# A change to a kernel

A Trainium2 kernel in Tile for eight cores. Each change is traced through the code before it is run; then its result is given, and at the end why.

## The inputs

From the reference program:

~~~python
kernel_name = 'mk_seq_preln_d1_jaxref_r4_206d28'
~~~

The reference program's inputs, by name, type and shape, before any split over the cores:

~~~text
L0_attn_x: bfloat16 [8, 1024, 256]
L0_attn_Wqkv: bfloat16 [256, 768]
L0_attn_Wo: bfloat16 [256, 256]
L0_attn_bo: bfloat16 [256]
L0_ffn_cn_w1: bfloat16 [256, 256]
L0_ffn_cn_b1: bfloat16 [256]
L0_ffn_cn_w2: bfloat16 [256, 128]
L0_ffn_cn_b2: bfloat16 [128]
L0_ffn_cn_w3: bfloat16 [128, 64]
L0_ffn_cn_b3: bfloat16 [64]
L0_ffn_cn_w4: bfloat16 [64, 1]
L0_ffn_cn_b4: bfloat16 [1]
L0_ffn_gc_w1: bfloat16 [256, 128]
L0_ffn_gc_b1: bfloat16 [128]
L0_ffn_gc_w2: bfloat16 [128, 64]
L0_ffn_gc_b2: bfloat16 [64]
L0_ffn_gc_w3: bfloat16 [64, 1]
L0_ffn_gc_b3: bfloat16 [1]
L0_ffn_adaptive_range: bfloat16 [1]
~~~

## The kernel

This version passes the check below.

~~~python
from contextlib import ExitStack
import ml_dtypes
import numpy as np
from concourse import mybir
from concourse.kernels.custom_comms.mesh import tile_mesh_allgather_device
BF = mybir.dt.bfloat16
F32 = mybir.dt.float32
ACT = mybir.ActivationFunctionType
ALU = mybir.AluOpType
T, C, H, D = 1024, 256, 16, 16
G = 4
EPS = 1e-5
def input_shard_spec():
    return {"L0_attn_x": (("core_a", "core_b", "hbm"), None, None)}
def _constants():
    half = D // 2
    inv = 1.0 / 10000.0 ** (np.arange(half, dtype=np.float64) / half)
    ang = np.arange(T, dtype=np.float64)[None, :] * inv[:, None]
    cos = np.repeat(np.cos(ang), 2, axis=0)
    sin = np.repeat(np.sin(ang), 2, axis=0)
    sin[0::2] *= -1.0
    trig = np.tile(np.concatenate([cos, sin], axis=0), (4, 1))
    fold = np.zeros((128, 128))
    for r in range(128):
        for c in range(128):
            if r // 32 == c // 32 and r % 16 == c % 16:
                fold[r, c] = 1.0
    bf = ml_dtypes.bfloat16
    return trig.astype(bf), fold.astype(bf), np.eye(128).astype(bf)
def kernel(tc, ins, outs):
    nc = tc.nc
    out = outs[0]
    trig_np, fold_np, eye_np = _constants()
    trig_d = nc.inline_tensor(trig_np, name="c_trig")
    fold_d = nc.inline_tensor(fold_np, name="c_fold")
    eye_d = nc.inline_tensor(eye_np, name="c_eye")
    I = {k.replace("L0_", ""): v for k, v in ins.items()}
    with (
        tc.sbuf_pool(name="const", bufs=1) as cp,
        tc.sbuf_pool(name="work", bufs=3) as wp,
        tc.psum_pool(name="ps", bufs=1) as pp,
        ExitStack() as stack,
    ):
        sp = stack.enter_context(tc.psum_pool(name="scores", bufs=3))
        nc.scalar.preload_act_table_set("natural_log_exp_and_others")
        xv = I["attn_x"][0].rearrange("(t p) c -> p t c", p=128)
        x = cp.tile([128, 8, C], BF, name="x")
        nc.sync.dma_start(out=x[:, 0:4, :], in_=xv[:, 0:4, :])
        wqkv = cp.tile([128, 2, 768], BF, name="wqkv")
        nc.scalar.dma_start(out=wqkv[:], in_=I["attn_Wqkv"][:, :].rearrange("(k p) n -> p k n", p=128))
        eye = cp.tile([128, 128], BF, name="eye")
        nc.sync.dma_start(out=eye[:], in_=eye_d[:, :])
        trig = cp.tile([128, T], BF, name="trig")
        nc.scalar.dma_start(out=trig[:], in_=trig_d[:, :])
        fold = cp.tile([128, 128], BF, name="fold")
        nc.sync.dma_start(out=fold[:], in_=fold_d[:, :])
        nc.sync.dma_start(out=x[:, 4:8, :], in_=xv[:, 4:8, :])
        def load(key, shape, view):
            t = cp.tile(shape, BF, name="w_" + key)
            nc.sync.dma_start(out=t[:], in_=view)
            return t
        wo = load("wo", [128, 2, C], I["attn_Wo"][:, :].rearrange("(k p) n -> p k n", p=128))
        w1 = load("w1", [128, 2, C], I["ffn_cn_w1"][:, :].rearrange("(k p) n -> p k n", p=128))
        w2 = load("w2", [128, 2, 128], I["ffn_cn_w2"][:, :].rearrange("(k p) n -> p k n", p=128))
        w3 = load("w3", [128, 64], I["ffn_cn_w3"][:, :])
        w4 = cp.tile([128, 2], BF, name="w4")
        nc.gpsimd.memset(w4[:], 0.0)
        b3 = cp.tile([128, 1], BF, name="b3")
        for j in range(2):
            nc.sync.dma_start(out=w4[64 * j : 64 * j + 64, j : j + 1], in_=I["ffn_cn_w4"][:, :])
            nc.sync.dma_start(
                out=b3[64 * j : 64 * j + 64, :], in_=I["ffn_cn_b3"][:].rearrange("(p o) -> p o", o=1)
            )
        b1 = load("b1", [128, 2], I["ffn_cn_b1"][:].rearrange("(k p) -> p k", p=128))
        b2 = load("b2", [128, 1], I["ffn_cn_b2"][:].rearrange("(p o) -> p o", o=1))
        b4 = load("b4", [128, 1], I["ffn_cn_b4"][:].partition_broadcast(128))
        g1 = load("g1", [128, 2, 128], I["ffn_gc_w1"][:, :].rearrange("(k p) n -> p k n", p=128))
        g2 = load("g2", [128, 64], I["ffn_gc_w2"][:, :])
        g3 = load("g3", [64, 1], I["ffn_gc_w3"][:, :])
        gb1 = load("gb1", [128, 1], I["ffn_gc_b1"][:].rearrange("(p o) -> p o", o=1))
        gb2 = load("gb2", [64, 1], I["ffn_gc_b2"][:].rearrange("(p o) -> p o", o=1))
        gb3 = load("gb3", [128, 1], I["ffn_gc_b3"][:].partition_broadcast(128))
        ar = load("ar", [128, 1], I["ffn_adaptive_range"][:].partition_broadcast(128))
        bo = load("bo", [128, C], I["attn_bo"][:].partition_broadcast(128))
        wq = cp.tile([128, 2, H, 32], BF, name="wq")
        wk = cp.tile([128, 2, H, 32], BF, name="wk")
        for dst, off, eng in ((wk, 256, nc.vector), (wq, 0, nc.gpsimd)):
            src = wqkv[:, :, off : off + 256]
            for k in range(2):
                s4 = src[:, k, :].rearrange("p (h d) -> p h d", d=16)
                eng.tensor_copy(dst[:, k, :, 0:16], s4)
                s5 = src[:, k, :].rearrange("p (h i two) -> p h i two", i=8, two=2)
                d5 = dst[:, k, :, 16:32].rearrange("p h (i two) -> p h i two", two=2)
                eng.tensor_copy(d5[:, :, :, 0], s5[:, :, :, 1])
                eng.tensor_copy(d5[:, :, :, 1], s5[:, :, :, 0])
        V = cp.tile([128, 8, H, 32], BF, name="V")
        nc.gpsimd.memset(V[:, :, :, 16:32], 1.0)
        xn = cp.tile([128, 8, C], BF, name="xn")
        xnT = cp.tile([128, 2, T], BF, name="xnT")
        Qa = cp.tile([128, G, T], BF, name="Qa")
        Ka = cp.tile([128, G, T], BF, name="Ka")
        Kr = cp.tile([128, G, T], BF, name="Kr")
        On = cp.tile([128, 8, C], BF, name="On")
        OT = cp.tile([128, 2, T], BF, name="OT")
        xb = cp.tile([128, 8, C], F32, name="xb")
        x1 = cp.tile([128, 8, C], F32, name="x1")
        x0 = cp.tile([128, 8, C], BF, name="x0")
        x0T = cp.tile([128, 2, T], BF, name="x0T")
        j0 = cp.tile([128, 8, C], BF, name="j0")
        AB = cp.tile([128, 8, 2 * C], BF, name="AB")
        ones = cp.tile([128, 1], BF, name="ones")
        nc.gpsimd.memset(ones[:], 1.0 / T)
        eps = cp.tile([128, 1], F32, name="eps")
        nc.gpsimd.memset(eps[:], EPS)
        vcopy = nc.vector.tensor_copy
        def ln_stats(src, t0, n):
            mv = wp.tile([128, n, 2], F32, name="bnmv", bufs=3)
            for i in range(n):
                st = wp.tile([128, 6], F32, name="bnst", bufs=3)
                nc.vector.bn_stats(st[:], src[:, t0 + i, :])
                nc.vector.bn_aggr(mv[:, i, :], st[:])
            return mv
        def ln_apply(src, dst, t0, n, mv):
            r = wp.tile([128, n], F32, name="rstd", bufs=3)
            nc.scalar.activation(r[:], mv[:, :, 1], ACT.Ln, bias=eps[:])
            nc.scalar.activation(r[:], r[:], ACT.Exp, scale=-0.5)
            for i in range(n):
                nc.vector.tensor_scalar(
                    dst[:, t0 + i, :], src[:, t0 + i, :], mv[:, i, 0:1], r[:, i : i + 1], ALU.subtract, ALU.mult
                )
        def misc(shape, dt, name):
            return pp.tile(shape, dt, name=name, tag="misc", bufs=1)
        def transposes(src, dstT, t0, n, eng):
            ps = misc([128, 2, n, 128], BF, "tp")
            for i in range(n):
                for k in range(2):
                    nc.tensor.transpose(ps[:, k, i, :], src[:, t0 + i, k * 128 : (k + 1) * 128], eye[:])
            eng(dstT[:, :, t0 * 128 : (t0 + n) * 128], ps[:].rearrange("p k a b -> p k (a b)"))
        def project(w, dst, g, qt, ps):
            sl = slice(qt * 512, (qt + 1) * 512)
            for k in range(2):
                nc.tensor.matmul(
                    ps, w[:, k, 4 * g : 4 * g + 4, :].rearrange("p h d -> p (h d)"), xnT[:, k, sl],
                    start=(k == 0), stop=(k == 1),
                )
            nc.vector.tensor_tensor(dst[:, g, sl], ps, trig[:, sl], ALU.mult)
        def folded(g, qt, ps, eng):
            sl = slice(qt * 512, (qt + 1) * 512)
            nc.tensor.matmul(ps, fold[:], Ka[:, g, sl], start=True, stop=True)
            eng(Kr[:, g, sl], ps)
        def values(t, n, ps, eng):
            for j in range(n):
                for k in range(2):
                    nc.tensor.matmul(
                        ps[:, j, :], xnT[:, k, (t + j) * 128 : (t + j + 1) * 128], wqkv[:, k, 512:768],
                        start=(k == 0), stop=(k == 1),
                    )
            eng(V[:, t : t + n, :, 0:16], ps.rearrange("p j (h d) -> p j h d", d=16))
        def f_q(g, qt):
            return lambda: project(wq, Qa, g, qt, misc([128, 512], F32, "qp")[:])
        def f_k(g, qt):
            return lambda: project(wk, Ka, g, qt, misc([128, 512], F32, "kp")[:])
        def f_fold(g, qt):
            return lambda: folded(g, qt, misc([128, 512], F32, "kfp")[:], vcopy)
        def f_v(t):
            return lambda: values(t, 2, misc([128, 2, C], F32, "vp")[:], vcopy)
        def units(qt):
            d = 4 * qt
            u = [[(kb, 0, 512, 0)] for kb in range(d)]
            return u + [[(d, 0, 512, 0)], [(d + 1, 128, 384, 0), (d + 3, 384, 128, 384)], [(d + 2, 256, 256, 0)]]
        steps = [(g, qt, u, i) for g in range(G) for qt in range(2) for i, u in enumerate(units(qt))]
        Ps, Os = {}, {}
        def scores(s, pair):
            g, qt, unit, _ = steps[s]
            S = sp.tile([128, 2, 512], F32, name="S", tag="S", bufs=3)
            P = wp.tile([128, 2, 512], BF, name="P", bufs=8)
            Ps[s, pair] = P
            for kb, c0, w, off in unit:
                for j in range(2):
                    r = 32 * (2 * pair + j)
                    nc.tensor.matmul(
                        S[:, j, off : off + w],
                        Kr[r : r + 32, g, kb * 128 : (kb + 1) * 128],
                        Qa[r : r + 32, g, qt * 512 + c0 : qt * 512 + 512],
                        start=True, stop=True, skip_group_check=True,
                    )
            width = sum(u[2] for u in unit)
            nc.scalar.activation(P[:, :, 0:width], S[:, :, 0:width], ACT.Exp, scale=D**-0.5)
            for kb, c0, w, off in unit:
                if kb >= 4 * qt:
                    blk = P[:, :, off : off + 128]
                    nc.gpsimd.affine_select(
                        blk, blk, pattern=[[0, 2], [1, 128]], compare_op=ALU.is_ge, fill=0.0,
                        base=0, channel_multiplier=-1,
                    )
        def weighted(s):
            g, qt, unit, i = steps[s]
            if i == 0:
                Os[g, qt] = pp.tile([128, 512], F32, name="O", tag="O", bufs=1)
            O = Os[g, qt]
            n = len(units(qt))
            for kb, c0, w, off in unit:
                for pair in range(2):
                    P = Ps[s, pair]
                    for j in range(2):
                        h = 2 * pair + j
                        nc.tensor.matmul(
                            O[32 * h : 32 * h + 32, c0:512], V[:, kb, 4 * g + h, :], P[:, j, off : off + w],
                            start=(i == 0), stop=(i == n - 1), skip_group_check=True,
                            tile_position=(0, 32 * h),
                        )
            return i == n - 1
        def normalize(g, t, osb, n):
            ps = misc([128, n, 4, 32], BF, "ot")
            for i in range(n):
                nc.tensor.transpose(
                    ps[:, i, :, :].rearrange("p h d -> p (h d)"), osb[:, i * 128 : (i + 1) * 128], eye[:]
                )
            rec = wp.tile([128, n, 4, 1], F32, name="rec", bufs=2)
            nc.vector.reciprocal(rec[:], ps[:, :, :, 16:17])
            nc.vector.tensor_tensor(
                On[:, t : t + n, 64 * g : 64 * g + 64].rearrange("p t (h d) -> p t h d", d=16),
                ps[:, :, :, 0:16], rec[:].to_broadcast([128, n, 4, 16]), ALU.mult,
            )
        def flip(k, t, n, eng):
            ps = misc([128, n, 128], BF, "flip")
            for i in range(n):
                nc.tensor.transpose(ps[:, i, :], On[:, t + i, k * 128 : (k + 1) * 128], eye[:])
            eng(OT[:, k, t * 128 : (t + n) * 128], ps[:].rearrange("p a b -> p (a b)"))
        def finish_group(g, qt):
            osb = wp.tile([128, 512], BF, name="osb", bufs=2)
            vcopy(osb[:], Os[g, qt][:])
            queue.insert(0, (None, lambda: normalize(g, 4 * qt, osb, 4)))
            if g % 2:
                queue.insert(2, (None, lambda: flip(g // 2, 4 * qt, 4, vcopy)))
        def out_proj(t, ks, dst):
            ps = misc([128, 2, C], F32, "yp")
            for j in range(2):
                for k in ks:
                    nc.tensor.matmul(
                        ps[:, j, :], OT[:, k, (t + j) * 128 : (t + j + 1) * 128], wo[:, k, :],
                        start=(k == ks[0]), stop=(k == ks[-1]),
                    )
            nc.vector.tensor_tensor(dst[:, t : t + 2, :], ps[:], xb[:, t : t + 2, :], ALU.add)
        def twist(t):
            q = [x0[:, t : t + 2, 64 * m : 64 * m + 64] for m in range(4)]
            z = [j0[:, t : t + 2, 64 * m : 64 * m + 64] for m in range(4)]
            nc.gpsimd.tensor_copy(z[0], q[2])
            nc.gpsimd.tensor_scalar(z[1], q[3], -1.0, None, ALU.mult)
            nc.gpsimd.tensor_scalar(z[2], q[0], -1.0, None, ALU.mult)
            nc.gpsimd.tensor_copy(z[3], q[1])
        def f_ab(t, eng):
            def go():
                ps = misc([128, 2 * C], F32, "abp")
                for k in range(2):
                    nc.tensor.matmul(
                        ps[:], x0T[:, k, t * 128 : (t + 1) * 128], wAB[:, k, :], start=(k == 0), stop=(k == 1)
                    )
                eng(AB[:, t, :], ps[:])
            return go
        gparts = []
        def gsum(t0):
            ps = misc([128, 2], F32, "gm")
            for t in range(t0, t0 + 4):
                for k in range(2):
                    nc.tensor.matmul(
                        ps[:, k : k + 1], x0[:, t, k * 128 : (k + 1) * 128], ones[:],
                        start=(t == t0 and k == 0), stop=(t == t0 + 3), skip_group_check=True,
                    )
            s = cp.tile([128, 2], F32, name=f"gs{t0}")
            nc.vector.tensor_copy(s[:], ps[:])
            gparts.append(s)
        mvs = {}
        def f_post0():
            def stats(t):
                out_proj(t, [0, 1], x1)
                mvs[t] = ln_stats(x1, t, 2)
            def apply(t):
                ln_apply(x1, x0, t, 2, mvs[t])
                twist(t)
            fs = [lambda: stats(0), lambda: stats(2), lambda: out_proj(4, [0], xb), lambda: apply(0)]
            fs += [lambda: out_proj(6, [0], xb), lambda: apply(2)]
            fs += [lambda: transposes(x0, x0T, 0, 4, vcopy), lambda: gsum(0)]
            return fs + [f_ab(t, vcopy) for t in range(4)]
        mv = ln_stats(x, 0, 4)
        ln_apply(x, xn, 0, 4, mv)
        transposes(xn, xnT, 0, 4, nc.scalar.copy)
        ps = sp.tile([128, 2, 512], F32, name="kq0", tag="S", bufs=3)
        project(wk, Ka, 0, 0, ps[:, 0, :])
        project(wq, Qa, 0, 0, ps[:, 1, :])
        ps = sp.tile([128, 4, C], F32, name="v0", tag="S", bufs=3)
        folded(0, 0, misc([128, 512], F32, "kf0")[:], nc.scalar.copy)
        values(0, 4, ps[:], nc.scalar.copy)
        mv = ln_stats(x, 4, 4)
        ln_apply(x, xn, 4, 4, mv)
        sgn = cp.tile([128, 1], F32, name="sgn")
        nc.gpsimd.memset(sgn[0:64, :], 1.0)
        nc.gpsimd.memset(sgn[64:128, :], -1.0)
        wAB = cp.tile([128, 2, 2 * C], BF, name="wAB")
        for k in range(2):
            nc.gpsimd.tensor_copy(wAB[:, k, 0:C], w1[:, k, :])
        nc.gpsimd.tensor_scalar(wAB[:, 0, C:], w1[:, 1, :], sgn[:], -1.0, ALU.mult, ALU.mult)
        nc.gpsimd.tensor_scalar(wAB[:, 1, C:], w1[:, 0, :], sgn[:], None, ALU.mult)
        for t in range(8):
            nc.gpsimd.tensor_tensor(xb[:, t, :], x[:, t, :], bo[:], ALU.add)
        queue = [("X", lambda: transposes(xn, xnT, 4, 4, vcopy)), (("Q", 0, 1), f_q(0, 1))]
        queue += [(("K", 0, 1), f_k(0, 1)), (("K", 0, 1), f_fold(0, 1)), (("V", 1), f_v(4)), (("V", 1), f_v(6))]
        for g in range(1, G):
            for qt in range(2):
                queue += [(("K", g, qt), f_k(g, qt)), (("Q", g, qt), f_q(g, qt)), (("K", g, qt), f_fold(g, qt))]
        def pop():
            if queue:
                queue.pop(0)[1]()
        def need(key):
            while any(k == key for k, _ in queue):
                pop()
        def ready(s):
            g, qt, unit, i = steps[s]
            need(("Q", g, qt))
            if unit[0][0] >= 4 * qt:
                need(("K", g, qt))
        N = len(steps)
        with tc.manual_schedule(engines={mybir.EngineType.PE, mybir.EngineType.Activation}):
            scores(0, 0)
            scores(0, 1)
            for s in range(N + 1):
                if s + 1 < N:
                    ready(s + 1)
                    scores(s + 1, 0)
                    scores(s + 1, 1)
                if s >= 1:
                    g, qt, unit, _ = steps[s - 1]
                    if qt == 1 and unit[0][0] >= 4:
                        need(("V", 1))
                    if weighted(s - 1):
                        if (g, qt) != (G - 1, 1):
                            finish_group(g, qt)
                        if (g, qt) == (G - 1, 0):
                            queue += [(None, f) for f in f_post0()]
                if s < N:
                    pop()
                    if s < 3 or s >= N - 7:
                        pop()
            while queue:
                pop()
            g, qt = G - 1, 1
            osb = wp.tile([128, 512], BF, name="osb", bufs=2)
            for c0 in (0, 256):
                vcopy(osb[:, c0 : c0 + 256], Os[g, qt][:, c0 : c0 + 256])
            for t in (4, 6):
                normalize(g, t, osb[:, (t - 4) * 128 : (t - 2) * 128], 2)
            for t in (4, 6):
                flip(1, t, 2, nc.scalar.copy)
            for t in (4, 6):
                out_proj(t, [1], x1)
                mvs[t] = ln_stats(x1, t, 2)
            for t in (4, 6):
                ln_apply(x1, x0, t, 2, mvs[t])
            nc.scalar.preload_act_table_set("gelu_and_others")
            for t in (4, 6):
                transposes(x0, x0T, t, 2, nc.scalar.copy)
                twist(t)
            gsum(4)
        stack.close()
        fp = stack.enter_context(tc.psum_pool(name="ffn", bufs=3, reuse_waits="tile"))
        g3r = cp.tile([64, 128], BF, name="g3r")
        nc.gpsimd.tensor_copy(g3r[:], g3[:].to_broadcast([64, 128]))
        b4h = cp.tile([128, 1], F32, name="b4h")
        nc.gpsimd.tensor_scalar(b4h[:], b4[:], 0.5, None, ALU.mult)
        gb3h = cp.tile([128, 1], F32, name="gb3h")
        nc.gpsimd.tensor_scalar(gb3h[:], gb3[:], 0.5, None, ALU.mult)
        c3 = cp.tile([128, 1], F32, name="c3")
        nc.gpsimd.tensor_scalar(c3[:], ar[:], 0.3, None, ALU.mult)
        c7 = cp.tile([128, 1], F32, name="c7")
        nc.gpsimd.tensor_scalar(c7[:], ar[:], 0.7, None, ALU.mult)
        mine = cp.tile([128, 8, C], BF, name="mine")
        cA = cp.tile([128, 1], F32, name="cA")
        state = {}
        def global_net():
            gm = wp.tile([128, 2], BF, name="gmean")
            nc.vector.tensor_tensor(gm[:], gparts[0][:], gparts[1][:], ALU.add)
            ps = misc([128, 1], F32, "gh1")
            for k in range(2):
                nc.tensor.matmul(ps[:], g1[:, k, :], gm[:, k : k + 1], start=(k == 0), stop=(k == 1))
            gh1 = wp.tile([128, 1], BF, name="gh1s")
            nc.scalar.activation(gh1[:], ps[:], ACT.Gelu, bias=gb1[:])
            ps = misc([64, 1], F32, "gh2")
            nc.tensor.matmul(ps[:], g2[:], gh1[:], start=True, stop=True)
            gh2 = wp.tile([64, 1], BF, name="gh2s")
            nc.scalar.activation(gh2[:], ps[:], ACT.Gelu, bias=gb2[:])
            ps = misc([128, 1], F32, "gh3")
            nc.tensor.matmul(ps[:], g3r[:], gh2[:], start=True, stop=True)
            thg = wp.tile([128, 1], F32, name="thg")
            nc.scalar.activation(thg[:], ps[:], ACT.Tanh, bias=gb3h[:], scale=0.5)
            nc.vector.tensor_scalar(cA[:], thg[:], c7[:], 0.1, ALU.mult, ALU.add)
        def net(c, cyc):
            sl = slice(c * 256, (c + 1) * 256)
            ps = fp.tile([128, 2, 256], F32, name="h1p", tag="h1", bufs=3)
            h1 = wp.tile([128, 2, 256], BF, name="h1", bufs=4)
            for m in range(2):
                if cyc == 0:
                    for k in range(2):
                        nc.tensor.matmul(
                            ps[:, m, :], w1[:, k, m * 128 : (m + 1) * 128], x0T[:, k, sl], start=(k == 0), stop=(k == 1)
                        )
                else:
                    for i in range(2):
                        dst = ps[:, m, i * 128 : (i + 1) * 128]
                        da, db = state[c, "diag"][i]
                        nc.tensor.matmul(
                            dst, AB[:, 2 * c + i, m * 128 : (m + 1) * 128], da, start=True, stop=False,
                            skip_group_check=True,
                        )
                        nc.tensor.matmul(
                            dst, AB[:, 2 * c + i, C + m * 128 : C + (m + 1) * 128], db, start=False, stop=True,
                            skip_group_check=True,
                        )
                nc.scalar.activation(h1[:, m, :], ps[:, m, :], ACT.Gelu, bias=b1[:, m : m + 1])
            ps = fp.tile([128, 512], F32, name="hz", tag="hz", bufs=3)
            for k in range(2):
                nc.tensor.matmul(ps[:, 0:256], w2[:, k, :], h1[:, k, :], start=(k == 0), stop=(k == 1))
            h2 = wp.tile([128, 256], BF, name="h2", bufs=4)
            nc.scalar.activation(h2[:], ps[:, 0:256], ACT.Gelu, bias=b2[:])
            for i in range(2):
                nc.tensor.matmul(
                    ps[64 * i : 64 * i + 64, 256:384], w3[:], h2[:, i * 128 : (i + 1) * 128], start=True, stop=True,
                    skip_group_check=True, tile_position=(0, 64 * i),
                )
            h3 = wp.tile([128, 128], BF, name="h3", bufs=4)
            nc.scalar.activation(h3[:], ps[:, 256:384], ACT.Gelu, bias=b3[:])
            nc.tensor.matmul(ps[:, 384:386], h3[:], w4[:], start=True, stop=True, skip_group_check=True)
            th = wp.tile([128, 2], F32, name="th", bufs=8)
            nc.scalar.activation(th[:], ps[:, 384:386], ACT.Tanh, bias=b4h[:], scale=0.5)
            state[c, "th"] = th
        def small(name):
            return wp.tile([128, 2], F32, name=name, bufs=8)
        def update(c, cyc):
            cn = small("cn")
            nc.vector.tensor_scalar(cn[:], state[c, "th"][:], c3[:], cA[:], ALU.mult, ALU.add)
            if cyc == 0:
                a, b = None, cn
            else:
                a0, b0 = state[c, "ab"]
                a, b, t = small("a"), small("b"), small("t")
                nc.vector.tensor_tensor(t[:], cn[:], b0[:], ALU.mult)
                if a0 is None:
                    nc.vector.tensor_tensor(b[:], cn[:], b0[:], ALU.add)
                    nc.vector.tensor_scalar(a[:], t[:], -1.0, 1.0, ALU.mult, ALU.add)
                else:
                    nc.vector.tensor_tensor(a[:], a0[:], t[:], ALU.subtract)
                    nc.vector.tensor_tensor(t[:], cn[:], a0[:], ALU.mult)
                    nc.vector.tensor_tensor(b[:], b0[:], t[:], ALU.add)
            state[c, "ab"] = (a, b)
            if cyc < 2:
                ds = []
                for i in range(2):
                    dd = []
                    for v in (a, b):
                        if v is None:
                            dd.append(eye[:])
                            continue
                        d = wp.tile([128, 128], BF, name="diag", bufs=16)
                        nc.vector.tensor_scalar(d[:], eye[:], v[:, i : i + 1], None, ALU.mult)
                        dd.append(d[:])
                    ds.append(dd)
                state[c, "diag"] = ds
            else:
                for i in range(2):
                    t = 2 * c + i
                    t1 = wp.tile([128, C], F32, name="t1")
                    nc.vector.scalar_tensor_tensor(
                        t1[:], x0[:, t, :], a[:, i : i + 1], x1[:, t, :], ALU.mult, ALU.add
                    )
                    nc.vector.scalar_tensor_tensor(
                        mine[:, t, :], j0[:, t, :], b[:, i : i + 1], t1[:], ALU.mult, ALU.add
                    )
        net(0, 0)
        net(1, 0)
        global_net()
        for cyc in range(3):
            for c in range(4):
                if cyc or c > 1:
                    net(c, cyc)
                if cyc == 0 and c == 2:
                    for t in range(4, 8):
                        f_ab(t, vcopy)()
                update(c, cyc)
        every = cp.tile([128, 8, 8 * C], BF, name="every")
        tile_mesh_allgather_device(
            tc, every[:], mine[:].rearrange("p t c -> p (t c)"), "R p f -> S p R f", replica_groups=[list(range(8))]
        )
        for r in range(8):
            eng = nc.sync if r % 2 else nc.scalar
            eng.dma_start(
                out=out[r].rearrange("(t p) c -> p t c", p=128),
                in_=every[:, r, :].rearrange("p (t c) -> p t c", c=C),
            )
~~~

## The check

Each version is built for the chip and then run in the instruction-level simulator with its race detector on. The run must end, and the outputs must be finite and agree with the reference within bounds. A version can fail by a data race, a semaphore race, a deadlock, NaN or inf, wrong values, a read of memory that it has not written, or a refusal by the build. The simulator fills memory that was never written with NaN and refuses most reads of bytes that still belong to an earlier tile. Tile gives a tile its slot at its first write; tiles of one tag take their slots in the order in which the code first writes them, while other ready work may be reordered; a deadlock over slots is found when the kernel is built.

## Change 1, to the kernel above

~~~diff
--- before.py
+++ after.py
@@ -84,15 +84,14 @@
         bo = load("bo", [128, C], I["attn_bo"][:].partition_broadcast(128))
         wq = cp.tile([128, 2, H, 32], BF, name="wq")
         wk = cp.tile([128, 2, H, 32], BF, name="wk")
-        for dst, off, eng in ((wk, 256, nc.vector), (wq, 0, nc.gpsimd)):
+        for dst, off, copy in ((wk, 256, nc.scalar.copy), (wq, 0, nc.gpsimd.tensor_copy)):
             src = wqkv[:, :, off : off + 256]
             for k in range(2):
-                s4 = src[:, k, :].rearrange("p (h d) -> p h d", d=16)
-                eng.tensor_copy(dst[:, k, :, 0:16], s4)
+                copy(dst[:, k, :, 0:16], src[:, k, :].rearrange("p (h d) -> p h d", d=16))
                 s5 = src[:, k, :].rearrange("p (h i two) -> p h i two", i=8, two=2)
                 d5 = dst[:, k, :, 16:32].rearrange("p h (i two) -> p h i two", two=2)
-                eng.tensor_copy(d5[:, :, :, 0], s5[:, :, :, 1])
-                eng.tensor_copy(d5[:, :, :, 1], s5[:, :, :, 0])
+                copy(d5[:, :, :, 0], s5[:, :, :, 1])
+                copy(d5[:, :, :, 1], s5[:, :, :, 0])
         V = cp.tile([128, 8, H, 32], BF, name="V")
         nc.gpsimd.memset(V[:, :, :, 16:32], 1.0)
         xn = cp.tile([128, 8, C], BF, name="xn")
@@ -128,8 +127,27 @@
                 nc.vector.tensor_scalar(
                     dst[:, t0 + i, :], src[:, t0 + i, :], mv[:, i, 0:1], r[:, i : i + 1], ALU.subtract, ALU.mult
                 )
+        misc_from = [(pp, "misc", 1)]
+        I32 = mybir.dt.int32
+        def ln_newton(src, dst, t0, n, mv):
+            v = wp.tile([128, n], F32, name="nv", bufs=3)
+            nc.vector.tensor_scalar(v[:], mv[:, :, 1], EPS, None, ALU.add)
+            y = wp.tile([128, n], F32, name="ny", bufs=3)
+            nc.vector.tensor_scalar(y[:].bitcast(I32), v[:].bitcast(I32), 1, None, ALU.logical_shift_right)
+            nc.vector.tensor_scalar(y[:].bitcast(I32), y[:].bitcast(I32), -1, 0x5F3759DF, ALU.mult, ALU.add)
+            t = wp.tile([128, n], F32, name="nt", bufs=3)
+            for _ in range(3):
+                nc.vector.tensor_tensor(t[:], y[:], y[:], ALU.mult)
+                nc.vector.tensor_tensor(t[:], t[:], v[:], ALU.mult)
+                nc.vector.tensor_scalar(t[:], t[:], -0.5, 1.5, ALU.mult, ALU.add)
+                nc.vector.tensor_tensor(y[:], y[:], t[:], ALU.mult)
+            for i in range(n):
+                nc.vector.tensor_scalar(
+                    dst[:, t0 + i, :], src[:, t0 + i, :], mv[:, i, 0:1], y[:, i : i + 1], ALU.subtract, ALU.mult
+                )
         def misc(shape, dt, name):
-            return pp.tile(shape, dt, name=name, tag="misc", bufs=1)
+            pool, tag, bufs = misc_from[0]
+            return pool.tile(shape, dt, name=name, tag=tag, bufs=bufs)
         def transposes(src, dstT, t0, n, eng):
             ps = misc([128, 2, n, 128], BF, "tp")
             for i in range(n):
@@ -168,7 +186,8 @@
             d = 4 * qt
             u = [[(kb, 0, 512, 0)] for kb in range(d)]
             return u + [[(d, 0, 512, 0)], [(d + 1, 128, 384, 0), (d + 3, 384, 128, 384)], [(d + 2, 256, 256, 0)]]
-        steps = [(g, qt, u, i) for g in range(G) for qt in range(2) for i, u in enumerate(units(qt))]
+        order = [(0, 0), (1, 0), (0, 1), (2, 0), (3, 0), (1, 1), (2, 1), (3, 1)]
+        steps = [(g, qt, u, i) for g, qt in order for i, u in enumerate(units(qt))]
         Ps, Os = {}, {}
         def scores(s, pair):
             g, qt, unit, _ = steps[s]
@@ -278,21 +297,18 @@
             def apply(t):
                 ln_apply(x1, x0, t, 2, mvs[t])
                 twist(t)
-            fs = [lambda: stats(0), lambda: stats(2), lambda: out_proj(4, [0], xb), lambda: apply(0)]
-            fs += [lambda: out_proj(6, [0], xb), lambda: apply(2)]
+            fs = [lambda: stats(0), lambda: stats(2), lambda: apply(0), lambda: apply(2)]
             fs += [lambda: transposes(x0, x0T, 0, 4, vcopy), lambda: gsum(0)]
             return fs + [f_ab(t, vcopy) for t in range(4)]
-        mv = ln_stats(x, 0, 4)
-        ln_apply(x, xn, 0, 4, mv)
+        for t in (0, 2):
+            ln_apply(x, xn, t, 2, ln_stats(x, t, 2))
         transposes(xn, xnT, 0, 4, nc.scalar.copy)
         ps = sp.tile([128, 2, 512], F32, name="kq0", tag="S", bufs=3)
         project(wk, Ka, 0, 0, ps[:, 0, :])
         project(wq, Qa, 0, 0, ps[:, 1, :])
-        ps = sp.tile([128, 4, C], F32, name="v0", tag="S", bufs=3)
         folded(0, 0, misc([128, 512], F32, "kf0")[:], nc.scalar.copy)
-        values(0, 4, ps[:], nc.scalar.copy)
-        mv = ln_stats(x, 4, 4)
-        ln_apply(x, xn, 4, 4, mv)
+        for t in (4, 6):
+            ln_apply(x, xn, t, 2, ln_stats(x, t, 2))
         sgn = cp.tile([128, 1], F32, name="sgn")
         nc.gpsimd.memset(sgn[0:64, :], 1.0)
         nc.gpsimd.memset(sgn[64:128, :], -1.0)
@@ -303,66 +319,6 @@
         nc.gpsimd.tensor_scalar(wAB[:, 1, C:], w1[:, 0, :], sgn[:], None, ALU.mult)
         for t in range(8):
             nc.gpsimd.tensor_tensor(xb[:, t, :], x[:, t, :], bo[:], ALU.add)
-        queue = [("X", lambda: transposes(xn, xnT, 4, 4, vcopy)), (("Q", 0, 1), f_q(0, 1))]
-        queue += [(("K", 0, 1), f_k(0, 1)), (("K", 0, 1), f_fold(0, 1)), (("V", 1), f_v(4)), (("V", 1), f_v(6))]
-        for g in range(1, G):
-            for qt in range(2):
-                queue += [(("K", g, qt), f_k(g, qt)), (("Q", g, qt), f_q(g, qt)), (("K", g, qt), f_fold(g, qt))]
-        def pop():
-            if queue:
-                queue.pop(0)[1]()
-        def need(key):
-            while any(k == key for k, _ in queue):
-                pop()
-        def ready(s):
-            g, qt, unit, i = steps[s]
-            need(("Q", g, qt))
-            if unit[0][0] >= 4 * qt:
-                need(("K", g, qt))
-        N = len(steps)
-        with tc.manual_schedule(engines={mybir.EngineType.PE, mybir.EngineType.Activation}):
-            scores(0, 0)
-            scores(0, 1)
-            for s in range(N + 1):
-                if s + 1 < N:
-                    ready(s + 1)
-                    scores(s + 1, 0)
-                    scores(s + 1, 1)
-                if s >= 1:
-                    g, qt, unit, _ = steps[s - 1]
-                    if qt == 1 and unit[0][0] >= 4:
-                        need(("V", 1))
-                    if weighted(s - 1):
-                        if (g, qt) != (G - 1, 1):
-                            finish_group(g, qt)
-                        if (g, qt) == (G - 1, 0):
-                            queue += [(None, f) for f in f_post0()]
-                if s < N:
-                    pop()
-                    if s < 3 or s >= N - 7:
-                        pop()
-            while queue:
-                pop()
-            g, qt = G - 1, 1
-            osb = wp.tile([128, 512], BF, name="osb", bufs=2)
-            for c0 in (0, 256):
-                vcopy(osb[:, c0 : c0 + 256], Os[g, qt][:, c0 : c0 + 256])
-            for t in (4, 6):
-                normalize(g, t, osb[:, (t - 4) * 128 : (t - 2) * 128], 2)
-            for t in (4, 6):
-                flip(1, t, 2, nc.scalar.copy)
-            for t in (4, 6):
-                out_proj(t, [1], x1)
-                mvs[t] = ln_stats(x1, t, 2)
-            for t in (4, 6):
-                ln_apply(x1, x0, t, 2, mvs[t])
-            nc.scalar.preload_act_table_set("gelu_and_others")
-            for t in (4, 6):
-                transposes(x0, x0T, t, 2, nc.scalar.copy)
-                twist(t)
-            gsum(4)
-        stack.close()
-        fp = stack.enter_context(tc.psum_pool(name="ffn", bufs=3, reuse_waits="tile"))
         g3r = cp.tile([64, 128], BF, name="g3r")
         nc.gpsimd.tensor_copy(g3r[:], g3[:].to_broadcast([64, 128]))
         b4h = cp.tile([128, 1], F32, name="b4h")
@@ -375,7 +331,6 @@
         nc.gpsimd.tensor_scalar(c7[:], ar[:], 0.7, None, ALU.mult)
         mine = cp.tile([128, 8, C], BF, name="mine")
         cA = cp.tile([128, 1], F32, name="cA")
-        state = {}
         def global_net():
             gm = wp.tile([128, 2], BF, name="gmean")
             nc.vector.tensor_tensor(gm[:], gparts[0][:], gparts[1][:], ALU.add)
@@ -394,97 +349,195 @@
             nc.scalar.activation(thg[:], ps[:], ACT.Tanh, bias=gb3h[:], scale=0.5)
             nc.vector.tensor_scalar(cA[:], thg[:], c7[:], 0.1, ALU.mult, ALU.add)
         def net(c, cyc):
-            sl = slice(c * 256, (c + 1) * 256)
-            ps = fp.tile([128, 2, 256], F32, name="h1p", tag="h1", bufs=3)
-            h1 = wp.tile([128, 2, 256], BF, name="h1", bufs=4)
+            t0 = 4 * c
+            sl = slice(c * 512, (c + 1) * 512)
+            h1 = wp.tile([128, 2, 512], BF, name="h1", bufs=3)
             for m in range(2):
+                ps = fp.tile([128, 512], F32, name="h1p", tag="f", bufs=6)
                 if cyc == 0:
                     for k in range(2):
                         nc.tensor.matmul(
-                            ps[:, m, :], w1[:, k, m * 128 : (m + 1) * 128], x0T[:, k, sl], start=(k == 0), stop=(k == 1)
+                            ps[:], w1[:, k, m * 128 : (m + 1) * 128], x0T[:, k, sl], start=(k == 0), stop=(k == 1)
                         )
                 else:
-                    for i in range(2):
-                        dst = ps[:, m, i * 128 : (i + 1) * 128]
-                        da, db = state[c, "diag"][i]
-                        nc.tensor.matmul(
-                            dst, AB[:, 2 * c + i, m * 128 : (m + 1) * 128], da, start=True, stop=False,
-                            skip_group_check=True,
-                        )
-                        nc.tensor.matmul(
-                            dst, AB[:, 2 * c + i, C + m * 128 : C + (m + 1) * 128], db, start=False, stop=True,
-                            skip_group_check=True,
-                        )
-                nc.scalar.activation(h1[:, m, :], ps[:, m, :], ACT.Gelu, bias=b1[:, m : m + 1])
-            ps = fp.tile([128, 512], F32, name="hz", tag="hz", bufs=3)
+                    for i in range(4):
+                        for q, d in enumerate(state[c, "diag"][i]):
+                            nc.tensor.matmul(
+                                ps[:, i * 128 : (i + 1) * 128],
+                                AB[:, t0 + i, q * C + m * 128 : q * C + (m + 1) * 128], d,
+                                start=(q == 0), stop=(q == 1), skip_group_check=True,
+                            )
+                nc.scalar.activation(h1[:, m, :], ps[:], ACT.Gelu, bias=b1[:, m : m + 1])
+            yield
+            ps = fp.tile([128, 512], F32, name="h2p", tag="f", bufs=6)
             for k in range(2):
-                nc.tensor.matmul(ps[:, 0:256], w2[:, k, :], h1[:, k, :], start=(k == 0), stop=(k == 1))
-            h2 = wp.tile([128, 256], BF, name="h2", bufs=4)
-            nc.scalar.activation(h2[:], ps[:, 0:256], ACT.Gelu, bias=b2[:])
+                nc.tensor.matmul(ps[:], w2[:, k, :], h1[:, k, :], start=(k == 0), stop=(k == 1))
+            h2 = wp.tile([128, 512], BF, name="h2", bufs=3)
+            nc.scalar.activation(h2[:], ps[:], ACT.Gelu, bias=b2[:])
+            yield
+            ps = fp.tile([128, 260], F32, name="h3p", tag="f", bufs=6)
+            for j in range(2):
+                nc.tensor.matmul(
+                    ps[64 * j : 64 * j + 64, 0:256], w3[:], h2[:, j * 256 : (j + 1) * 256], start=True, stop=True,
+                    skip_group_check=True, tile_position=(0, 64 * j),
+                )
+            h3 = wp.tile([128, 256], BF, name="h3", bufs=3)
+            nc.scalar.activation(h3[:], ps[:, 0:256], ACT.Gelu, bias=b3[:])
+            yield
             for i in range(2):
                 nc.tensor.matmul(
-                    ps[64 * i : 64 * i + 64, 256:384], w3[:], h2[:, i * 128 : (i + 1) * 128], start=True, stop=True,
-                    skip_group_check=True, tile_position=(0, 64 * i),
-                )
-            h3 = wp.tile([128, 128], BF, name="h3", bufs=4)
-            nc.scalar.activation(h3[:], ps[:, 256:384], ACT.Gelu, bias=b3[:])
-            nc.tensor.matmul(ps[:, 384:386], h3[:], w4[:], start=True, stop=True, skip_group_check=True)
-            th = wp.tile([128, 2], F32, name="th", bufs=8)
-            nc.scalar.activation(th[:], ps[:, 384:386], ACT.Tanh, bias=b4h[:], scale=0.5)
+                    ps[:, 256 + i : 260 : 2], h3[:, i * 128 : (i + 1) * 128], w4[:], start=True, stop=True,
+                    skip_group_check=True,
+                )
+            th = wp.tile([128, 4], F32, name="th", bufs=4)
+            nc.scalar.activation(th[:], ps[:, 256:260], ACT.Tanh, bias=b4h[:], scale=0.5)
             state[c, "th"] = th
         def small(name):
-            return wp.tile([128, 2], F32, name=name, bufs=8)
+            return wp.tile([128, 4], F32, name=name, bufs=4)
         def update(c, cyc):
             cn = small("cn")
             nc.vector.tensor_scalar(cn[:], state[c, "th"][:], c3[:], cA[:], ALU.mult, ALU.add)
+            if cyc == 2:
+                for i in range(4):
+                    base, js = state[c, "pre"][i]
+                    nc.vector.scalar_tensor_tensor(
+                        mine[:, 4 * c + i, :], js[:], cn[:, i : i + 1], base[:], ALU.mult, ALU.add
+                    )
+                return
             if cyc == 0:
-                a, b = None, cn
+                state[c, "c1"] = cn
+                vs = (None, cn)
             else:
-                a0, b0 = state[c, "ab"]
+                c1 = state[c, "c1"]
                 a, b, t = small("a"), small("b"), small("t")
-                nc.vector.tensor_tensor(t[:], cn[:], b0[:], ALU.mult)
-                if a0 is None:
-                    nc.vector.tensor_tensor(b[:], cn[:], b0[:], ALU.add)
-                    nc.vector.tensor_scalar(a[:], t[:], -1.0, 1.0, ALU.mult, ALU.add)
-                else:
-                    nc.vector.tensor_tensor(a[:], a0[:], t[:], ALU.subtract)
-                    nc.vector.tensor_tensor(t[:], cn[:], a0[:], ALU.mult)
-                    nc.vector.tensor_tensor(b[:], b0[:], t[:], ALU.add)
-            state[c, "ab"] = (a, b)
-            if cyc < 2:
-                ds = []
-                for i in range(2):
-                    dd = []
-                    for v in (a, b):
-                        if v is None:
-                            dd.append(eye[:])
-                            continue
-                        d = wp.tile([128, 128], BF, name="diag", bufs=16)
-                        nc.vector.tensor_scalar(d[:], eye[:], v[:, i : i + 1], None, ALU.mult)
-                        dd.append(d[:])
-                    ds.append(dd)
-                state[c, "diag"] = ds
-            else:
-                for i in range(2):
-                    t = 2 * c + i
-                    t1 = wp.tile([128, C], F32, name="t1")
-                    nc.vector.scalar_tensor_tensor(
-                        t1[:], x0[:, t, :], a[:, i : i + 1], x1[:, t, :], ALU.mult, ALU.add
-                    )
-                    nc.vector.scalar_tensor_tensor(
-                        mine[:, t, :], j0[:, t, :], b[:, i : i + 1], t1[:], ALU.mult, ALU.add
-                    )
-        net(0, 0)
-        net(1, 0)
+                nc.vector.tensor_tensor(t[:], cn[:], c1[:], ALU.mult)
+                nc.vector.tensor_tensor(b[:], cn[:], c1[:], ALU.add)
+                nc.vector.tensor_scalar(a[:], t[:], -1.0, 1.0, ALU.mult, ALU.add)
+                vs = state[c, "ab"] = (a, b)
+            ds = []
+            for i in range(4):
+                dd = []
+                for v in vs:
+                    if v is None:
+                        dd.append(eye[:])
+                        continue
+                    d = wp.tile([128, 128], BF, name="diag", bufs=16)
+                    nc.vector.tensor_scalar(d[:], eye[:], v[:, i : i + 1], None, ALU.mult)
+                    dd.append(d[:])
+                ds.append(dd)
+            state[c, "diag"] = ds
+        def prefinal(c):
+            a, b = state[c, "ab"]
+            state[c, "pre"] = []
+            for i in range(4):
+                t = 4 * c + i
+                base = wp.tile([128, C], F32, name="base", bufs=8)
+                js = wp.tile([128, C], F32, name="js", bufs=8)
+                u = wp.tile([128, C], F32, name="u", bufs=4)
+                nc.gpsimd.tensor_scalar(u[:], x0[:, t, :], b[:, i : i + 1], None, ALU.mult)
+                nc.vector.scalar_tensor_tensor(
+                    base[:], x0[:, t, :], a[:, i : i + 1], x1[:, t, :], ALU.mult, ALU.add
+                )
+                nc.vector.scalar_tensor_tensor(
+                    base[:], j0[:, t, :], b[:, i : i + 1], base[:], ALU.mult, ALU.add
+                )
+                nc.vector.scalar_tensor_tensor(js[:], j0[:, t, :], a[:, i : i + 1], u[:], ALU.mult, ALU.subtract)
+                state[c, "pre"].append((base, js))
+        def f_v0():
+            values(0, 4, sp.tile([128, 4, C], F32, name="v0", tag="S", bufs=3)[:], vcopy)
+        def f_group(g, qt):
+            return [(("K", g, qt), f_k(g, qt)), (("K", g, qt), f_fold(g, qt)), (("Q", g, qt), f_q(g, qt))]
+        queue = [("V0", f_v0)] + f_group(1, 0)
+        queue += [("X", lambda: transposes(xn, xnT, 4, 4, vcopy)), (("Q", 0, 1), f_q(0, 1))]
+        queue += [(("K", 0, 1), f_k(0, 1)), (("K", 0, 1), f_fold(0, 1)), ("V1", f_v(4)), ("V1", f_v(6))]
+        for g, qt in order[3:]:
+            queue += f_group(g, qt)
+        def pop(i=0):
+            if queue:
+                queue.pop(i)[1]()
+        def need(key):
+            while True:
+                hit = [i for i, (k, _) in enumerate(queue) if k == key]
+                if not hit:
+                    return
+                pop(hit[0])
+        def ready(s):
+            g, qt, unit, i = steps[s]
+            if qt == 1:
+                need("X")
+            need(("Q", g, qt))
+            if qt == 0 or unit[0][0] >= 4:
+                need(("K", g, qt))
+        N = len(steps)
+        with tc.manual_schedule(engines={mybir.EngineType.PE, mybir.EngineType.Activation}):
+            scores(0, 0)
+            scores(0, 1)
+            for s in range(N + 1):
+                if s + 1 < N:
+                    ready(s + 1)
+                    scores(s + 1, 0)
+                    scores(s + 1, 1)
+                if s >= 1:
+                    g, qt, unit, _ = steps[s - 1]
+                    need("V0")
+                    if qt == 1 and unit[0][0] >= 4:
+                        need("V1")
+                    if weighted(s - 1):
+                        if (g, qt) != (G - 1, 1):
+                            finish_group(g, qt)
+                        if (g, qt) == (1, 1):
+                            queue += [(None, lambda t=t: out_proj(t, [0], xb)) for t in (4, 6)]
+                        if (g, qt) == (G - 1, 0):
+                            queue += [(None, f) for f in f_post0()]
+                if s < N - 1:
+                    pop()
+                    if s < 8 or s % 4 == 0:
+                        pop()
+            assert not queue
+            stack.close()
+            fp = stack.enter_context(tc.psum_pool(name="ffn", bufs=6, reuse_waits="tile"))
+            misc_from[0] = (fp, "f", 6)
+            nc.scalar.preload_act_table_set("gelu_and_others")
+            state = {}
+            thread = net(0, 0)
+            next(thread)
+            g, qt = G - 1, 1
+            osb = wp.tile([128, 512], BF, name="osb", bufs=2)
+            for c0 in (0, 256):
+                vcopy(osb[:, c0 : c0 + 256], Os[g, qt][:, c0 : c0 + 256])
+            for t in (4, 6):
+                normalize(g, t, osb[:, (t - 4) * 128 : (t - 2) * 128], 2)
+            for t in (4, 6):
+                flip(1, t, 2, vcopy)
+            for t in (4, 6):
+                out_proj(t, [1], x1)
+            next(thread)
+            next(thread)
+            mv = ln_stats(x1, 4, 4)
+            ln_newton(x1, x0, 4, 4, mv)
+            for _ in thread:
+                pass
+            gsum(4)
+            for t in (4, 6):
+                transposes(x0, x0T, t, 2, nc.scalar.copy)
+        for t in (4, 6):
+            twist(t)
         global_net()
-        for cyc in range(3):
-            for c in range(4):
-                if cyc or c > 1:
-                    net(c, cyc)
-                if cyc == 0 and c == 2:
-                    for t in range(4, 8):
-                        f_ab(t, vcopy)()
+        update(0, 0)
+        n1 = net(1, 0)
+        next(n1)
+        for t in range(4, 8):
+            f_ab(t, vcopy)()
+        for _ in n1:
+            pass
+        update(1, 0)
+        for cyc in (1, 2):
+            for c in range(2):
+                for _ in net(c, cyc):
+                    pass
                 update(c, cyc)
+                if cyc == 1:
+                    prefinal(c)
         every = cp.tile([128, 8, 8 * C], BF, name="every")
         tile_mesh_allgather_device(
             tc, every[:], mine[:].rearrange("p t c -> p (t c)"), "R p f -> S p R f", replica_groups=[list(range(8))]
~~~

### Trace

1. Hunks in order.
 - Weight copies: `wk` moves to `nc.scalar.copy`; `wq` stays on GpSimd.
 - `misc_from` redirects `misc`; `ln_newton` is new (tags nv, ny, nt).
 - `order` permutes `steps`.
 - `f_post0` loses two `out_proj` calls.
 - The head splits its layer norms by two; `v0` becomes a queue item.
 - Constants move ahead of the attention loop.
 - `net` is a generator over 512 tokens with tag "f", 6 slots.
 - `update` and `prefinal` restructure the last cycle (base, js, u).
 - Queue, pops, `assert not queue`, `stack.close()` and `fp` now sit inside the manual schedule.

2. Weight copies. `copy(dst[:, k, :, 0:16], ...)` and the two swapped copies write the same columns from the same sources. All operands are bf16 in SBUF, legal for ScalarE. All 32 columns of each head get written.

3. Does `assert not queue` hold? `units` gives 3 entries for qt 0 and 7 for qt 1, so N = 12 + 28 = 40. Step ranges: (0,0) 0-2, (1,0) 3-5, (0,1) 6-12, (2,0) 13-15, (3,0) 16-18, (1,1) 19-25, (2,1) 26-32, (3,1) 33-39. The queue starts with 1+3+2+4+15 = 25 items.
 - s=0..2 pop two each: V0,K10 / fold10,Q10 / X,Q01; 19 left.
 - s=3 adds a normalize, pops it and K01; 18. s=4: 16. s=5: 14 (V6 and K20 gone).
 - s=6 adds normalize and flip, pops normalize and fold20; 14. s=7 pops flip and Q20; 12. s=8: 10. s=9..11: 7. s=12: 5.
 - s=13 adds and pops a normalize; 5. s=14, 15: 3. s=16 adds one, pops two; 2. s=17, 18: 0.
 - s=19 adds normalize, flip and ten post items, pops one; 11. s=20: 9. s=21..23: 6. s=24: 4. s=25: 3.
 - s=26 adds normalize, flip and two `out_proj`, pops one; 6. s=27: 5. s=28: 3. s=29..31: 0.
 - s=33 adds the (2,1) normalize and pops it.
 The queue is empty at s=39, and the assertion holds.

4. Is any attention operand read before its producer is issued? `scores(3)` comes at s=2; K10, its fold and Q10 were popped at s=0 and 1. `scores(6)` at s=5 needs Q01, popped at s=2. Diagonal blocks of (0,1) start at step 10; K01 and its fold went at s=3 and 4. V0 is popped at s=0, before `weighted(0)` at s=1; V4 and V6 at s=4 and 5. Every later group is projected by s=18, before (1,1) is scored. No NaN source here.

5. Flip and projection order. `flip(0, 0)` follows both normalizes of groups 0 and 1. `flip(1, 0)` needs (2,0), popped at s=16, and (3,0), popped at s=19; it is popped at s=20, ahead of `stats(0)`. For the second half, the queue at s=26 reads normalize, ab1, flip, ab2, ab3, out_proj 4, out_proj 6. Hence `xb` receives its k=0 share at s=30 and 31, before `out_proj(t, [1], x1)` reads it. The tail flip needs the (2,1) normalize, popped at s=33.

6. Slots of tag S, three of two banks: kq0, S(0,0), S(0,1), S(1,0), S(1,1), v0. The sixth reuses the slot of S(0,1), whose Exp precedes it in ACT order and does not depend on v0. No cycle. P keeps about six live tiles of 8. O has one slot; `vcopy(osb[:], Os[g, qt][:])` empties it before the next group.

7. PSUM after `stack.close()`. `pp` keeps misc and O, 2 banks; scores returned 6, and `fp` takes six 2 KiB slots: 8 total. `Os[3, 1]` lives in `pp`, so its late copy is still valid. Can tag f lock up? The order is h1p, h1p, ot, ot, flip, flip, yp, yp, h2p, h3p, gm, tp, tp. yp waits for the two Gelus, already earlier in ACT order; h2p and h3p wait for the DVE reads of ot; gm waits for a flip copy. h3p is first written at stage three and finished before `gsum(4)`; its slot is wanted again only at the sixteenth tile. Each wait points back in code order.

8. `net`. Stage one reads x0T columns 0:512, filled at s=24. In h3p, `ps[:, 256 + i : 260 : 2]` takes columns 256+i and 258+i. Half j of h3 holds tokens j*256, so column 256+2j+i is tile 2j+i, matching `cn[:, i : i + 1]`. The second `start=True` clears bits of the bank; the Trainium skill's PSUM page says only bits, not data, are cleared, and nothing accumulates onto the first pair. The diag pairs close each 128-column group before the next starts, which is safe too. The matmul into columns 256:260 needs h3, hence follows the Gelu's read of that bank.

9. Last-cycle algebra. Previously a' = a - cb and b' = b + ca, with output x1 + a'x0 + b'j0. Now base = x1 + a x0 + b j0 and js = a j0 - b x0; output base + c js. Equal. base and js each take 8 of 8 slots. Diags: 4+4+8+8 = 24 over 16; the last eight reuse cycle-0 tiles already consumed by both cycle-1 nets.

10. `ln_newton`. The shifted bits are near 5e8, and the ALU is fp32, exact only below 2^24 by the skill's VectorE page. Does this spoil the result? Rounding costs tens of units in the last place, about 1e-5 relative in the seed. Three Newton trips, y(1.5 - 0.5vy²), take a 3.5% seed to fp32 level. The shift alone runs in raw-bit mode, separate from the arithmetic, and 0x5F3759DF fits int32. All operands are SBUF.

11. Names and tables. `fp` and `state` are closures bound before `net(0, 0)` runs. After `preload_act_table_set("gelu_and_others")` only Gelu, Tanh and copy follow; the last norm avoids Ln and Exp. SBUF: about 140 KiB const (every is 32) plus roughly 53 KiB work, some 193 KiB against about 208. The allgather's own storage is not printed.

12. Weighing: no step ended in a fault. The riskiest new access is `fp` reusing the scores banks inside the manual schedule, closed by the waits that Tile keeps under `reuse_waits="tile"` and the back-pointing waits of step 7. The int32 arithmetic is the other residue, tolerated by the Newton trips. The forecast is that the version passes.

Verdict before the run: it passes the check (chance of passing: 79 in 100).

### Result

The version passed the check.

## Why change 1 passed

A near version read memory that it had not written, or went out of bounds:

~~~text
concourse.bass_interp.WorkerFailure: Worker process crashed during simulation: 1 (exit code 1), 2 (exit code 1), 3 (exit code 1), 4 (exit code 1), 5 (exit code 1), 6 (exit code 1), 7 (exit code 1), 8 (exit code 1)
Worker 1 raised RuntimeError: Attempt to read data for sbuf tensor OT_177 (id: 37) accessed memory that's uninitialized
(The other workers' errors are in this exception's `raised`, and on stderr.)
~~~

From that version to this one:

~~~diff
--- before.py
+++ after.py
@@ -298,6 +298,5 @@
                 ln_apply(x1, x0, t, 2, mvs[t])
                 twist(t)
-            fs = [lambda: stats(0), lambda: stats(2), lambda: out_proj(4, [0], xb), lambda: apply(0)]
-            fs += [lambda: out_proj(6, [0], xb), lambda: apply(2)]
+            fs = [lambda: stats(0), lambda: stats(2), lambda: apply(0), lambda: apply(2)]
             fs += [lambda: transposes(x0, x0T, 0, 4, vcopy), lambda: gsum(0)]
             return fs + [f_ab(t, vcopy) for t in range(4)]
@@ -487,4 +486,6 @@
                         if (g, qt) != (G - 1, 1):
                             finish_group(g, qt)
+                        if (g, qt) == (1, 1):
+                            queue += [(None, lambda t=t: out_proj(t, [0], xb)) for t in (4, 6)]
                         if (g, qt) == (G - 1, 0):
                             queue += [(None, f) for f in f_post0()]
~~~

The change permutes the groups: `order = [(0, 0), (1, 0), (0, 1), (2, 0), (3, 0), (1, 1), (2, 1), (3, 1)]`. `(G - 1, 0)` now ends before `(1, 1)`. `out_proj(t, [0], xb)` for t = 4 and 6 reads `OT[:, 0, 512:1024]`, which only `flip(0, 4, 4, vcopy)` writes, and `finish_group` queues that flip when `(1, 1)` ends.

The line that keeps this right stands directly after `finish_group(g, qt)`: `if (g, qt) == (1, 1):`, which appends the two projections behind the flip. At s=26 the queue is normalize, ab1, flip, ab2, ab3, out_proj 4, out_proj 6; the flip is popped at s=28, the projections at s=30 and s=31.

The near version kept both projections in `f_post0`, queued at s=19. Flip and stats(0) go at s=20, stats(2) at s=21, and `out_proj(4, [0], xb)` at s=22, four steps before `(1, 1)` ends. Its run reports `OT_177` read as `uninitialized`; the message names no instruction, but by the queue order the matmuls of that call are the first to read bytes of `OT` that nothing has written. The former step list finished `(1, 1)` first, which protected the same lines. The rule comes from the code's emission order and the message: Tile orders accesses that the code makes, and cannot put a later write before an earlier read.

On a chip. No chip run of this version is shown, and a pass in the simulator leaves that open.

The trace in hindsight. The forecast was right. Step 5 decided it: the projections queued on `(1, 1)` come after the flip that fills their half of `OT`. Step 3's queue counts recount correctly from 25 to the empty queue, as do step 7's slot order, step 8's columns and step 9's 24 diagonals. Three clauses are false, none of them harmful. Step 1 places the queue inside the manual schedule, but `queue = [("V0", f_v0)] + f_group(1, 0)` stands before `with tc.manual_schedule`. Step 4 says that every later group is projected before (1,1) is scored, but the Q projection of (3,1) is popped at the end of s=18, after `scores(19)`; it is first read at s=32. Step 6 places v0 in ACT order, but v0 is evacuated by `vcopy`, on VectorE, and what counts is that the Exp comes earlier in the code. Step 12 ranked the reuse of the scores banks as riskiest and left out the `OT` read, though step 5 had closed it. Its appeal to `reuse_waits="tile"` rests on builder behaviour that is not printed. The pass settles the doubts about space (the allgather's storage was unseen) and the `fp` slots and, in the simulator, the int32 rounding in `ln_newton`.

To carry over. When a change reorders the groups feeding a work queue, check for each queued reader that its trigger comes no earlier than the group whose queued step writes its bytes, and run the queue to see that the writer is popped first.
